# Adaptive-norm transformer block with latent attention and repeated top-two expert layers

A Trainium2 kernel in raw Bass, and a series of changes to it. Each change is traced through the code, then its result is given.

The kernel runs three blocks of per-engine programs: `prep` normalises and modulates the input and builds rotated query and key rows, `attention` computes masked softmax attention in 8 groups of 4 heads, and `ffn` runs 4 rounds of a four-expert layer over 4 chunks of 512 tokens. In `ffn` the tensor engine computes `up` and `down` for 256 (chunk, expert, quarter) steps, the scalar engine applies the activation, and the vector engine's `combine` adds a bias and weights each expert's output by its gate into one of two `part` slots. The gpsimd engine's `accumulate` adds `part` into `m.cur`. At the end `last` and `last_sum` multiply each chunk's sum by `m.gbd` into the PSUM tensors `plog` and `pcw`, `result` adds that to `m.x`, and the sync engine stores the chunk. Counting semaphores such as `part_ok`, `add_ok`, `last_ok` and `out_ok` order the engines.

## The inputs

The reference program's inputs, by name, type and shape:

~~~text
L0_attn_x: float32 [2, 1024, 128]
L0_attn_wq: float32 [128, 128]
L0_attn_w_down: float32 [128, 64]
L0_attn_wk_up: float32 [64, 128]
L0_attn_wv_up: float32 [64, 128]
L0_attn_wo: float32 [128, 128]
L0_ffn_Wg: float32 [4, 128, 4]
L0_ffn_bg: float32 [4, 4]
L0_ffn_W1: float32 [4, 128, 512]
L0_ffn_b1: float32 [4, 512]
L0_ffn_W2: float32 [4, 512, 128]
L0_ffn_b2: float32 [4, 128]
L0_c: float32 [2, 128]
L0_wmod: float32 [128, 768]
~~~

## The kernel

This version passes the check below. Parts that the changes do not touch are left out, as marked.

~~~python
import concourse.bass as bass
import numpy as np
from concourse import mybir
from contextlib import ExitStack
F32 = mybir.dt.float32
F32R = mybir.dt.float32r
BF16 = mybir.dt.bfloat16
I32 = mybir.dt.int32
ALU = mybir.AluOpType
ACT = mybir.ActivationFunctionType
AX = mybir.AxisListType
P = 128
B, T, E = 2, 1024, 128
NH, D = 16, 8
LAT = 64
NE, R, FF = 4, 4, 512
PAGE = 32
TOK = B * T
NT = TOK // P
CH = 512
NCH = TOK // CH
TPC = CH // P
JB = T // P
TPB = T // CH
HG = 4
NG = NH // HG
GROUPS = B * NG
SLOTS = 3
SCALE = float(D) ** -0.5
EPS = 1e-5
ROOT_GUESS = 1597463007
ROOT_STEPS = 3
Q_PIECE = [0, 0, 1]
K_PIECE = [0, 1, 0]
TERMS = len(Q_PIECE)
HROWS = 32
ROW_MAX = TERMS * D
ROW_PAGE = ROW_MAX + 2
ROW_END = ROW_PAGE + 4
NPAGE = T // PAGE
PPB = P // PAGE
MASKED = -3.0e38
UNITS = [
# ... lines 44 to 54 left out
NU = len(UNITS)
FIRST_UNIT = [0, 3]
LAST_UNIT = [2, NU - 1]
BINS = [
# ... lines 59 to 69 left out
PAIRS = HG // 2
NBINS = len(BINS) * PAIRS
LEAD = 4
TURN_AFTER = 2 * PAIRS
PARTS = 3
PAIR_HEADS = [2, 0]
BUSY, BUSY_LAST = 256, 3
BUSY_PREP, BUSY_START, BUSY_TURN = 5, 1, 1
BUSY_SHORT, BUSY_FULL = 2, 2
# ... lines 79 to 85 left out
SCORE_PIECES = [cut(ROW_PAGE, ROW_END, [(j, off, q0, nq, P if j // TPC == c else 0, True) for j, off, q0, nq in blocks])
                for c, blocks in UNITS]
BIN_PIECES = [cut(ROW_MAX, ROW_END, [(t, x * keys, k0, keys, P if k0 + keys == (t + 1) * P else 0, False)
                                     for x, (t, k0) in enumerate(blocks)])
              for blocks, keys, _, _ in BINS]
MOST_PIECES = max(len(p) for p in SCORE_PIECES + BIN_PIECES)
class Mem:
    def __init__(self, nc, stack):
        self.nc, self.stack = nc, stack
    def sb(self, name, shape, dt=F32):
        return self.stack.enter_context(self.nc.sbuf_tensor(name, shape, dt))
    def ps(self, name, shape, dt=F32):
        return self.stack.enter_context(self.nc.psum_tensor(name, shape, dt))
    def sem(self, name):
        return self.stack.enter_context(self.nc.semaphore(name))
def adaln_block(nc, w, out):
    with ExitStack() as stack:
        m = Mem(nc, stack)
        m.w, m.out = w, out
        m.qp = nc.dram_tensor("q_rows", (GROUPS, HG, HROWS, T), F32).ap()
        m.kp = nc.dram_tensor("k_rows", (GROUPS, HG, HROWS, T), F32).ap()
# ... lines 107 to 163 left out
def chunk_tiles(c):
    return slice(TPC * c, TPC * (c + 1))
# ... lines 166 to 177 left out
def prep(nc, m, l):
# ... lines 179 to 206 left out
    with nc.Block() as block:
        @block.sync
        def _(sp):
            x_dram = w["x"].rearrange("b (t p) e -> p (b t) e", p=P)
            for c in range(NCH):
                sp.dma_start(m.x[:, TPC * c:TPC * (c + 1), :], x_dram[:, TPC * c:TPC * (c + 1), :]).then_inc(in_x[c], 16)
                if c == 0:
                    for dst, name in ((wq, "wq"), (wd, "w_down"), (wk, "wk_up"), (wv, "wv_up")):
                        sp.dma_start(dst[:, :], w[name]).then_inc(in_w, 16)
            sp.dma_start(m.wo[:, :], w["wo"]).then_inc(m.in_wo, 16)
            for rows, dst in ((w["k_rows"], m.kp), (w["q_rows"], m.qp)):
                sp.dma_start(dst.rearrange("g h r t -> (g h) r t")[:, ROW_MAX:HROWS, :],
                             rows.rearrange("(a r) t -> a r t", a=1).broadcast_to([GROUPS * HG, HROWS - ROW_MAX, T]))\
                    .then_inc(in_rows, 16)
            for c in range(TPB):
                sp.wait_ge(piece0, 2 * (c + 1))
                sp.wait_ge(piece1, 2 * (c + 1))
                store_rows(sp, m, c)
            sp.wait_ge(in_rows, 32)
            sp.wait_ge(pieces_out, 16 * 2 * TPB * TERMS)
            load_group(sp, m, 0, 0)
            load_group(sp, m, 1, 1)
        @block.scalar
        def _(act):
            act.dma_start(ct[:, :], w["c"]).then_inc(in_c, 16)
            act.dma_start(wmod[:, :], w["wmod"]).then_inc(in_mod, 16)
            act.dma_start(m.ident[:, :], w["ident"]).then_inc(in_mod, 16)
            act.wait_ge(in_c, 16)
            nc.scalar.activation(ce[:, :], ct[:, :], ACT.Exp, scale=-1.0).then_inc(exp_c, 1)
            act.dma_start(cos[:, :], w["cos"]).then_inc(in_tab, 16)
            act.dma_start(sin[:, :], w["sin"]).then_inc(in_tab, 16)
            def hidden(c):
                b = c // 2
                act.wait_ge(turn_ok, c + 1)
                nc.scalar.activation(m.cur[:, c, :], turned[c % 2][:, :], ACT.Identity,
                                     bias=m.modc[:, 0, b:b + 1], scale=m.modc[:, 1, b:b + 1]).then_inc(h_ok, 1)
            def first_piece(c, side):
                act.wait_ge(rot, 2 * c + side + 1)
                nc.scalar.activation(pieces[side][:, c, 0, :], ro[side][:, c % 2, :], ACT.Copy).then_inc(piece0, 1)
            act.wait_ge(mod_read, 1)
            hidden(0)
            def values(c):
                b, j = c // 2, TPC * (c % 2)
                act.wait_ge(v_ok, c + 1)
                nc.scalar.activation(m.v[:, b * NG:(b + 1) * NG, j:j + TPC, :],
                                     pmod[:, :].rearrange("p (j g r) -> p g j r", j=TPC, g=NG),
                                     ACT.Copy).then_inc(v_sb, 1)
            for c in range(NCH + 1):
                if c < NCH:
                    act.wait_ge(lat_ok, c + 1)
                    nc.scalar.activation(lat[:, c % 2, :], plat[0:LAT, :], ACT.Copy).then_inc(lat_sb, 1)
                if c == 0:
                    values(c)
                if c + 1 < NCH:
                    hidden(c + 1)
                if c >= 1:
                    first_piece(c - 1, 0)
                    first_piece(c - 1, 1)
                if 1 <= c < NCH:
                    values(c)
        @block.gpsimd
        def _(pool):
            for c in range(NCH):
                for side in range(2):
                    pool.wait_ge(piece0, 2 * c + side + 1)
                    nc.gpsimd.tensor_tensor(pieces[side][:, c, 1, :], ro[side][:, c % 2, :], pieces[side][:, c, 0, :],
                                            ALU.subtract).then_inc(piece1, 1)
        @block.vector
        def _(v):
# ... lines 276 to 296 left out
            def rotate(c):
                tab = slice(CH * (c % 2), CH * (c % 2) + CH)
                for side, (ready, pp) in enumerate(((q_ok, pq), (k_ok, pk))):
# ... lines 300 to 305 left out
                    if c >= 2:
                        v.wait_ge(piece0, n - 3)
                        v.wait_ge(piece1, n - 3)
                    nc.vector.tensor_tensor(ro[side][:, c % 2, :], rc[side][:, :], rs[side][:, :], ALU.add).then_inc(rot, 1)
            v.wait_ge(exp_c, 1)
            link(nc.vector.tensor_scalar(ce[:, :], ce[:, :], 1.0, None, ALU.add))
            link(nc.vector.reciprocal(ce[:, :], ce[:, :]))
            nc.vector.tensor_tensor(sc[:, :], ct[:, :], ce[:, :], ALU.mult).then_inc(silu_c, 1)
            moments([0])
            normed(0)
# ... lines 316 to 338 left out
        def _(pe):
# ... lines 340 to 343 left out
            for b in range(B):
                mm = nc.tensor.matmul(pmod[:, E + b * E:E + (b + 1) * E], sc[:, b:b + 1].broadcast_to([P, P]),
                                      wmod[:, 2 * E:3 * E], start=True, stop=True)
            mm.then_inc(mods, 1)
            def turn(c):
                pe.wait_ge(xn_ok, c + 1)
                if c >= 2:
                    pe.wait_ge(h_ok, c - 1)
                for i in range(TPC):
                    mm = nc.tensor.transpose(turned[c % 2][:, i * P:(i + 1) * P], xn[:, TPC * c + i, :], m.ident[:, :])
                mm.then_inc(turn_ok, 1)
            turn(0)
            pe.wait_ge(swap_ok, 1)
            for c in range(NCH):
                pe.wait_ge(h_ok, c + 1)
                if c >= 1:
                    pe.wait_ge(lat_sb, c)
                nc.tensor.matmul(plat[0:LAT, :], wd[:, :], m.cur[:, c, :], start=True, stop=True).then_inc(lat_ok, 1)
                if c >= 1 and c + 1 < NCH:
                    turn(c + 1)
                if c >= 1:
                    pe.wait_ge(rot_read, 2 * c)
                nc.tensor.matmul(pq[0][:, :], wq[:, :], m.cur[:, c, :], start=True, stop=True)
                nc.tensor.matmul(pq[1][:, :], wqs[:, :], m.cur[:, c, :], start=True, stop=True).then_inc(q_ok, 1)
                pe.wait_ge(lat_sb, c + 1)
                nc.tensor.matmul(pk[0][:, :], wk[:, :], lat[:, c % 2, :], start=True, stop=True)
                nc.tensor.matmul(pk[1][:, :], wks[:, :], lat[:, c % 2, :], start=True, stop=True).then_inc(k_ok, 1)
                if c == 0:
                    pe.wait_ge(mod_read, 2)
                if c >= 1:
                    pe.wait_ge(v_sb, c)
                for i in range(TPC):
                    mm = nc.tensor.matmul(pmod[:, i * P:(i + 1) * P], lat[:, c % 2, i * P:(i + 1) * P], wv[:, :],
                                          start=True, stop=True)
                mm.then_inc(v_ok, 1)
                if c == 0:
                    turn(1)
            for _ in range(BUSY_PREP):
                nc.tensor.matmul(turned[0][:, :], m.ident[:, :], m.cur[:, 0, :], start=True, stop=True)
def attention(nc, m, l):
    ST_RING, PROBS, MX_RING = 3, 3, 2
# ... lines 385 to 407 left out
    CHAIN = 3
    STEPS = GROUPS * NU
    MAXIMA = NBINS * GROUPS + GROUPS
    FIRST_TILE = STEPS - NU - LEAD + 2
    heads, turned, added = [mx[:, i, 0, :] for i in range(2)], mx[:, 0, 1, 0:P], mx[:, 1, 1, 0:E]
    TILES = 3 * TPC
    NORM_STEP = 10
# ... lines 415 to 422 left out
    def turn_due(m_unit):
        g, u = divmod(m_unit, NU)
        return g - 1 if 1 <= g <= GROUPS and u == TURN_AFTER // PAIRS - 1 else None
    with nc.Block() as block:
        @block.sync
        def _(sp):
            def max_rows(g):
                s = g % SLOTS
                sp.wait_ge(bin_read, turn_at(g) + 1)
                for h in range(HG):
                    n = 2 * JB
                    sp.dma_start(m.qs[s][HROWS * h + ROW_MAX:HROWS * h + ROW_MAX + 2, :].bitcast(F32),
                                 mrow[n * h:n * (h + 1), :]).then_inc(mrow_in[s], 16)
            for c in range(TPB, NCH):
                store_rows(sp, m, c)
            load_group(sp, m, 2, 2)
            sp.dma_start(w1_raw[:, :, :], m.w["W1"].rearrange("e h f -> h e f")).then_inc(w_in, 16)
            sp.dma_start(w2_raw[:, :, :], m.w["W2"].rearrange("e (c f) h -> f (e c) h", f=P)).then_inc(w_in, 16)
            sp.dma_start(m.wg[:, 0:R, :], m.w["Wg"]).then_inc(small_in, 16)
            sp.dma_start(m.wg[:, R:R + 1, :], m.w["Wg"][:, R - 1:R, :]).then_inc(small_in, 16)
            sp.dma_start(m.bg[:, 0:R, :, :], m.w["bg"]).then_inc(small_in, 16)
            sp.dma_start(m.bg[:, R:R + 1, :, :], m.w["bg"][:, R - 1:R, :, :]).then_inc(small_in, 16)
            sp.dma_start(m.b1[:, :, :], m.w["b1"]).then_inc(small_in, 16)
            sp.dma_start(m.b2[:, :], m.w["b2"]).then_inc(small_in, 16)
            sp.dma_start(m.tri[:, :, :, :], m.w["tri"]).then_inc(small_in, 16)
            sp.wait_ge(m.pieces_out, 16 * NCH * 2 * TERMS)
            for g in range(GROUPS):
                max_rows(g)
                if g >= 1 and g + 2 < GROUPS:
                    sp.wait_ge(st_done, HG * NU * g)
                    load_group(sp, m, g + 2, (g + 2) % SLOTS)
            sp.wait_ge(small_in, 112)
        @block.gpsimd
        def _(pool):
# ... lines 457 to 507 left out
            pool.wait_ge(h_ok, 1)
            nc.gpsimd.tensor_copy(m.cur_hi[:, 0, :], m.cur[:, 0, :]).then_inc(hi_ok, 1)
            pool.wait_ge(hi_ok, 1)
            nc.gpsimd.tensor_tensor(m.cur_lo[:, 0, :], m.cur[:, 0, :], m.cur_hi[:, 0, :], ALU.subtract).then_inc(cur_ok, 1)
        @block.scalar
        def _(act):
            def exps(k, h):
                u = k % NU
                n = sum(b[3] for b in UNITS[u][1])
                act.wait_ge(st_done, HG * k + h + 1)
                if h == 0 and k >= PROBS:
                    act.wait_ge(pv_done, k + 1 - PROBS)
                nc.scalar.activation(probs[k % PROBS][:, h, 0:n], st[:, (HG * k + h) % ST_RING, 0:n], ACT.Exp,
                                     scale=SCALE).then_inc(exp_done, 1)
            def keep_output(k):
                g, u = divmod(k, NU)
                c = UNITS[u][0]
                act.wait_ge(pv_done, k + 1)
                nc.scalar.activation(m.ovs[:, g, c, :], ov[:, :], ACT.Copy).then_inc(ov_read, 1)
            def hidden():
                act.wait_ge(ht_ok, 1)
                nc.scalar.activation(m.cur[:, 0, :], heads[(NORM_STEP + 1) % 2], ACT.Identity,
                                     bias=m.modc[:, 3, 0:1], scale=m.modc[:, 4, 0:1]).then_inc(h_ok, 1)
            for k in range(STEPS):
                for h in range(HG):
                    exps(k, h)
                    if k == STEPS - 1 and h == 1:
                        hidden()
                if k >= 1 and (k - 1) % NU in LAST_UNIT:
                    keep_output(k - 1)
            keep_output(STEPS - 1)
        @block.vector
        def _(v):
            def read_bin(g, n):
# ... lines 542 to 547 left out
                nc.vector.tensor_reduce(mcol[g % 2][:, PAIR_HEADS[pair]:PAIR_HEADS[pair] + 2, slot:slot + step * (len(blocks) - 1) + 1:step],
                                        mx[:, at % MX_RING, :, 0:len(blocks) * keys].rearrange("p h (b k) -> p h b k", k=keys),
                                        AX.X, ALU.max, negate=True).then_inc(bin_read, 1)
            def keep_rows(g):
                at = turn_at(g)
# ... lines 553 to 582 left out
            def divide(t):
                v.wait_ge(heads_ok, t + 1)
                if t >= 2:
                    v.wait_ge(back_ok, t - 1)
                o = heads[heads_use(t) % 2].rearrange("p (h r) -> p h r", r=32)
                nc.vector.reciprocal(rec[:, t % 2, :, :], o[:, :, D:D + 1]).then_inc(rec_ok, 1)
                v.wait_ge(rec_ok, t + 1)
                nc.vector.tensor_tensor(att[:, t % 2, :, :], o[:, :, 0:D],
                                        rec[:, t % 2, :, :].broadcast_to([P, NH, D]), ALU.mult).then_inc(att_ok, 1)
            def keep_turned(t):
                v.wait_ge(back_ok, t + 1)
                if t >= 2:
                    v.wait_ge(add_ok, t - 1)
                nc.vector.tensor_copy(att_t[:, t % 2, :], turned).then_inc(att_sb, 1)
            def residual(t):
                v.wait_ge(add_ok, t + 1)
                nc.vector.tensor_tensor(m.x[:, t, :], m.x[:, t, :], added, ALU.add).then_inc(x_ok, 1)
                v.wait_ge(x_ok, t + 1)
                nc.vector.bn_stats(m.stats[:, t, :], m.x[:, t, :]).then_inc(stat_ok, 1)
# ... lines 602 to 608 left out
            for b in range(B):
                nc.vector.tensor_tensor(m.wog[:, b, :], m.wo[:, :], gt[:, b, :], ALU.mult).then_inc(wog_ok, 1)
                nc.vector.tensor_scalar(m.gbd[:, b, :], m.ident[:, :], bt[:, b:b + 1], None, ALU.mult)
            for step in range(TILES + 3):
# ... lines 613 to 623 left out
        def _(pe):
# ... lines 625 to 632 left out
            def score(k, h, x):
# ... lines 634 to 638 left out
                if x == len(SCORE_PIECES[u]) - 1:
                    mm.then_inc(st_done, 1)
            def bin_room(g, n):
                at = bin_at(g, n)
# ... lines 643 to 646 left out
            def bin_piece(g, n, x):
# ... lines 648 to 654 left out
                if x == len(BIN_PIECES[b]) - 1:
                    mm.then_inc(bin_full, 1)
            def fill_bin(g, n):
                bin_room(g, n)
# ... lines 659 to 671 left out
            def quad(k, pair):
                g, u = divmod(k + NU + LEAD, NU)
                n = PAIRS * u + pair
                if g >= GROUPS and pair == 1 and k < FIRST_TILE + 2:
                    keep_busy_late(k)
                if g < GROUPS:
                    bin_room(g, n)
                    if pair == 1:
                        keep_busy(k, bin_at(g, n) % MX_RING)
                score_room(k, 2 * pair + 1)
                for x in range(MOST_PIECES):
                    for h in (2 * pair, 2 * pair + 1):
                        if x < len(SCORE_PIECES[k % NU]):
                            score(k, h, x)
                    if g < GROUPS and x < len(BIN_PIECES[n // PAIRS]):
                        bin_piece(g, n, x)
            def weigh(k):
                g, u = divmod(k, NU)
                s = g % SLOTS
                c, blocks = UNITS[u]
                pe.wait_ge(exp_done, HG * (k + 1))
                if u == 0:
                    pe.wait_ge(vs_ok, g + 1)
                if u in FIRST_UNIT and 2 * g + c > 0:
                    pe.wait_ge(ov_read, 2 * g + c)
                for j, off, q0, nq in blocks:
                    for h in range(HG):
                        mm = nc.tensor.matmul(ov[32 * h:32 * h + 32, q0:q0 + nq],
                                              vs[s][:, j, h, :], probs[k % PROBS][:, h, off:off + nq],
                                              start=u in FIRST_UNIT, stop=u in LAST_UNIT,
                                              skip_group_check=True)
                mm.then_inc(pv_done, 1)
            def turn_maxima(g):
                at = turn_at(g)
                pe.wait_ge(mchain, CHAIN * (g + 1))
                pe.wait_ge(bin_read, at + 1 - MX_RING)
                nc.tensor.transpose(mx[0:HG * 2 * JB, at % MX_RING, 0, 0:P],
                                    mpc[:, :, :, :].rearrange("p h c t -> p (h c t)"),
                                    m.ident[:, :]).then_inc(bin_full, 1)
            def to_tokens(t):
                b, c, i = t // JB, t % JB // TPC, t % TPC
# ... lines 713 to 717 left out
                for hg in range(NG):
                    mm = nc.tensor.transpose(heads[heads_use(t) % 2][:, hg * P:(hg + 1) * P],
                                             m.ovs[:, b * NG + hg, c, i * P:(i + 1) * P], m.ident[:, :])
                mm.then_inc(heads_ok, 1)
            def back(t):
                pe.wait_ge(att_ok, t + 1)
                if t >= 1:
                    pe.wait_ge(att_sb, t)
                nc.tensor.transpose(turned, att[:, t % 2, :, :].rearrange("p h d -> p (h d)"),
                                    m.ident[:, :]).then_inc(back_ok, 1)
            def wo(t):
                if t == 0:
                    pe.wait_ge(wog_ok, B)
                pe.wait_ge(att_sb, t + 1)
                if t >= 1:
                    pe.wait_ge(x_ok, t)
                nc.tensor.matmul(added, att_t[:, t % 2, :], m.wog[:, t // JB, :], start=True, stop=True).then_inc(add_ok, 1)
            def normed():
                pe.wait_ge(xn_ok, TPC)
                pe.wait_ge(att_ok, NORM_STEP)
                for i in range(TPC):
                    mm = nc.tensor.transpose(heads[(NORM_STEP + 1) % 2][:, i * P:(i + 1) * P], xn[:, i, :], m.ident[:, :])
                mm.then_inc(ht_ok, 1)
            def project(step):
                if 0 <= step < TILES:
                    to_tokens(step)
                if step == NORM_STEP:
                    normed()
                if 1 <= step <= TILES:
                    back(step - 1)
                if 2 <= step <= TILES + 1:
                    wo(step - 2)
            for _ in range(BUSY_START):
                nc.tensor.matmul(ov[:, :], m.ident[:, :], m.cur[:, 0, :], start=True, stop=True)
            for unit in range(NU + LEAD):
                for pair in range(PAIRS):
                    fill_bin(unit // NU, PAIRS * (unit % NU) + pair)
                    nc.tensor.matmul(ov[:, 0:BUSY], m.ident[:, :], m.cur[:, 0, 0:BUSY], start=True, stop=True)
                if turn_due(unit) is not None:
                    turn_maxima(turn_due(unit))
                    for _ in range(BUSY_TURN):
                        nc.tensor.matmul(ov[:, :], m.ident[:, :], m.cur[:, 0, :], start=True, stop=True)
            for k in range(STEPS):
                quad(k, 0)
                project(k - FIRST_TILE)
                quad(k, 1)
                if k >= 1:
                    weigh(k - 1)
                else:
                    for _ in range(BUSY_FULL):
                        nc.tensor.matmul(ov[:, :], m.ks[0][:, 0:P], m.ks[0][:, 0:CH], start=True, stop=True)
                if turn_due(k + NU + LEAD) is not None:
                    turn_maxima(turn_due(k + NU + LEAD))
            for step in range(STEPS - FIRST_TILE, TILES + 2):
                project(step)
            weigh(STEPS - 1)
            for _ in range(BUSY_LAST):
                nc.tensor.matmul(st[:, 0, :], m.w1_hi[:, 0, 0:P], m.w1_hi[:, 0, :], start=True, stop=True)
def ffn(nc, m, l):
    Q = FF // P
    K = NE * Q
    CHUNKS = R * NCH
    N = CHUNKS * K
    AHEAD, RING = 3, 4
    m.gates = nc.dram_tensor("gate_rows", (2, NE * TPC, P), F32).ap()
    cur_hi, cur_lo, cwb = m.cur_hi, m.cur_lo, m.cwb
    gel = [l.sb(f"gel{i}", [P, CH]) for i in range(RING)]
    gel_hi = [l.sb(f"gel_hi{i}", [P, CH], F32R) for i in range(RING)]
    gel_lo = [l.sb(f"gel_lo{i}", [P, CH], F32R) for i in range(RING)]
    part = l.sb("part", [P, 2, CH])
    log = l.sb("log", [P, TPC, NE])
    ge, gt = l.sb("at_least", [P, TPC, NE, NE]), l.sb("above", [P, TPC, NE, NE])
# ... lines 790 to 808 left out
    LINKS = 10
    def split_step(n):
        return n // K, n % K // Q, n % Q
    FIRST = 3 * TPC
    TO_TOKENS = [6, 8, 12, 17]
    DIVIDE = [7, 9, 13, 18]
    BACK = [8, 14, 18, 22]
    TURNED = [9, 15, 19, 23]
    WO = [10, 16, 20, 24]
    RESIDUAL = [11, 17, 21, 25]
    GUESS = 26
    SCALED = {2: 5, 3: 29}
    LINKS_ROOT = 4 * ROOT_STEPS
    FIRST_COMBINE = 6
    NORMED = {1: 1, 2: 10, 3: 31}
    HIDDEN = {1: 2, 2: 11, 3: 32}
    START = {0: -1, 1: 4, 2: 15, 3: 33, 4: 44}
    RANKS, TANH, WEIGHTS = (1, 3, 4, 5), 6, 7
    LAST = 28
# ... lines 828 to 833 left out
    heads, turned, added = plog, pcw[:, 0:P], pcw[:, P:P + E]
    def last_bank(c):
        return pcw if c % 2 else plog
    with nc.Block() as block:
        @block.tensor
        def _(pe):
            def up(n):
                k, e, q = split_step(n)
                c = k % NCH
                if n % K == 0 and k >= 1:
                    pe.wait_ge(cur_ok, k)
                if n >= RING:
                    pe.wait_ge(gel_ok, n - RING + 1)
                f = slice(q * P, (q + 1) * P)
                h = hid[n % RING][:, :]
                nc.tensor.matmul(h, m.w1_hi[:, e, f], cur_hi[:, c, :], start=True, stop=False)
                nc.tensor.matmul(h, m.w1_hi[:, e, f], cur_lo[:, c, :], start=False, stop=False)
                nc.tensor.matmul(h, m.w1_lo[:, e, f], cur_hi[:, c, :], start=False, stop=True).then_inc(hid_ok, 1)
            def down(n):
                k, e, q = split_step(n)
                if q == 0 and NE * k + e >= 2:
                    pe.wait_ge(part_ok, NE * k + e - 1)
                pe.wait_ge(lo_ok, n + 1)
                o, x, first, last = y[e % 2][:, :], e * Q + q, q == 0, q == Q - 1
                nc.tensor.matmul(o, m.w2_hi[:, x, :], gel_hi[n % RING][:, :], start=first, stop=False)
                nc.tensor.matmul(o, m.w2_lo[:, x, :], gel_hi[n % RING][:, :], start=False, stop=False)
                nc.tensor.matmul(o, m.w2_hi[:, x, :], gel_lo[n % RING][:, :], start=False, stop=last).then_inc(y_ok, 1)
            def logits(k):
                r, c = divmod(k, NCH)
                if r >= 1:
                    pe.wait_ge(add_ok, NE * (k - NCH + 1))
                elif k >= 1:
                    pe.wait_ge(h_ok, k)
# ... lines 867 to 870 left out
                for i in range(TPC):
                    mm = nc.tensor.matmul(plog[:, i * NE:(i + 1) * NE], m.cur[:, c, i * P:(i + 1) * P],
                                          m.wg[:, r, :], start=True, stop=True)
                mm.then_inc(log_ok, 1)
            def turn(k):
                pe.wait_ge(cw_ok, k + 1)
                if k >= 1:
                    pe.wait_ge(cwt_ok, k)
                if k in (1, 2):
                    pe.wait_ge(x_ok, 1 if k == 1 else 4)
                nc.tensor.transpose(pcw[0:NE * TPC, 0:P], cw[:, :, :].rearrange("p e t -> p (e t)"),
                                    m.ident[:, :]).then_inc(turn_ok, 1)
            def normed(c):
                if c == 1:
                    pe.wait_ge(chain, 1)
                else:
                    pe.wait_ge(att_ok, 2 if c == 2 else 4)
                pe.wait_ge(xn_ok, TPC * c)
                for i in range(TPC):
                    mm = nc.tensor.transpose(plog[:, i * P:(i + 1) * P], m.xn[:, TPC * c + i, :], m.ident[:, :])
                mm.then_inc(ht_ok, 1)
            def to_tokens(i):
                if i in (0, 3):
                    pe.wait_ge(chain, LINKS * (1 if i == 0 else 2) + 1)
                elif i == 1:
                    pe.wait_ge(att_ok, 1)
                else:
                    pe.wait_ge(h_ok, 2)
                for hg in range(NG):
                    mm = nc.tensor.transpose(heads[:, hg * P:(hg + 1) * P],
                                             m.ovs[:, NG + hg, 1, i * P:(i + 1) * P], m.ident[:, :])
                mm.then_inc(heads_ok, 1)
            def back(i):
                pe.wait_ge(att_ok, i + 1)
                if i < 2:
                    pe.wait_ge(cwt_ok, i + 1)
                else:
                    pe.wait_ge(x_ok, i)
                nc.tensor.transpose(turned, m.att[:, i % 2, :, :].rearrange("p h d -> p (h d)"),
                                    m.ident[:, :]).then_inc(back_ok, 1)
            def wo(i):
                pe.wait_ge(att_sb, i + 1)
                nc.tensor.matmul(added, m.att_t[:, i % 2, :], m.wog[:, B - 1, :], start=True, stop=True).then_inc(wo_ok, 1)
            def last(c):
                pe.wait_ge(add_ok, NE * (CHUNKS - NCH + c + 1))
                if c == 0:
                    pe.wait_ge(gap_ok, CHUNKS)
                elif c == 1:
                    pe.wait_ge(cwt_ok, CHUNKS)
                else:
                    pe.wait_ge(out_ok, c - 1)
                for i in range(TPC):
                    mm = nc.tensor.matmul(last_bank(c)[:, i * P:(i + 1) * P], m.cur[:, c, i * P:(i + 1) * P],
                                          m.gbd[:, c // 2, :], start=True, stop=True)
                mm.then_inc(last_ok, 1)
            def last_sum():
                c = NCH - 1
                pe.wait_ge(add_ok, NE * CHUNKS - 1)
                pe.wait_ge(out_ok, c - 1)
                for i in range(TPC):
                    nc.tensor.matmul(last_bank(c)[:, i * P:(i + 1) * P], m.cur[:, c, i * P:(i + 1) * P],
                                     m.gbd[:, c // 2, :], start=i == 0, stop=False, skip_group_check=True)
                pe.wait_ge(part_ok, NE * CHUNKS)
                for i in range(TPC):
                    mm = nc.tensor.matmul(last_bank(c)[:, i * P:(i + 1) * P], part[:, (NE - 1) % 2, i * P:(i + 1) * P],
                                          m.gbd[:, c // 2, :], start=False, stop=True, skip_group_check=True)
                mm.then_inc(last_ok, 1)
            def events(n):
                for c, at in NORMED.items():
                    if at == n:
                        normed(c)
                for i in range(TPC):
                    if WO[i] == n:
                        wo(i)
                    if TO_TOKENS[i] == n:
                        to_tokens(i)
                    if BACK[i] == n:
                        back(i)
                for k in range(CHUNKS):
                    if start(k) == n:
                        logits(k)
                    if turn_step(k) == n:
                        turn(k)
                    if k >= CHUNKS - NCH and K * k + LAST == n:
                        last(k - (CHUNKS - NCH))
            for n in range(AHEAD):
                up(n)
                if n == 0:
                    logits(0)
            for n in range(N):
                if n + AHEAD < N:
                    up(n + AHEAD)
                events(n)
                down(n)
            last_sum()
        @block.scalar
        def _(act):
            def gelu(n):
                k, e, q = split_step(n)
                act.wait_ge(hid_ok, n + 1)
                if n >= RING:
                    act.wait_ge(y_ok, n - RING + 1)
                bias = m.b1[:, e, q:q + 1]
                nc.scalar.activation(gel[n % RING][:, :], hid[n % RING][:, :], ACT.Gelu_apprx_tanh, bias=bias)
                nc.scalar.activation(gel_hi[n % RING][:, :], hid[n % RING][:, :], ACT.Gelu_apprx_tanh,
                                     bias=bias).then_inc(gel_ok, 1)
            def tanh(k):
                act.wait_ge(gap_ok, k + 1)
                nc.scalar.activation(th[:, :, :], gap[:, :, :], ACT.Tanh).then_inc(th_ok, 1)
            def keep(k):
                act.wait_ge(turn_ok, k + 1)
                if k >= 1:
                    act.wait_ge(gate_out, 16 * k)
                nc.scalar.activation(cwt[:, :], pcw[0:NE * TPC, 0:P], ACT.Copy).then_inc(cwt_ok, 1)
            def hidden(c):
                b = c // 2
                act.wait_ge(ht_ok, c)
                nc.scalar.activation(m.cur[:, c, :], plog[:, :], ACT.Identity,
                                     bias=m.modc[:, 3, b:b + 1], scale=m.modc[:, 4, b:b + 1]).then_inc(h_ok, 1)
            def events(n):
                for c, at in HIDDEN.items():
                    if at == n:
                        hidden(c)
                for k in range(1, CHUNKS):
                    if start(k) + TANH == n:
                        tanh(k)
                for k in range(CHUNKS):
                    if keep_step(k) == n:
                        keep(k)
# ... lines 1000 to 1006 left out
        def _(v):
# ... lines 1008 to 1018 left out
            def ranks(k, stage):
# ... lines 1020 to 1028 left out
                if stage == 1:
                    tri = [m.tri[:, i:i + 1, :, :].broadcast_to([P, TPC, NE, NE]) for i in range(2)]
                    nc.vector.tensor_tensor(ge[:, :, :, :], ge[:, :, :, :], tri[0], ALU.mult)
                    link(nc.vector.tensor_tensor(gt[:, :, :, :], gt[:, :, :, :], tri[1], ALU.mult))
                    link(nc.vector.tensor_tensor(ge[:, :, :, :], ge[:, :, :, :], gt[:, :, :, :], ALU.add))
                if stage == 2:
                    link(nc.vector.tensor_reduce(rank[:, :, :], ge[:, :, :, :], AX.X, ALU.add))
                    nc.vector.tensor_scalar(half[:, :, :], rank[:, :, :], 1.5, 0.5, ALU.is_lt, ALU.mult)
                    link(nc.vector.tensor_scalar(hdiff[:, :, :], rank[:, :, :], 0.5, None, ALU.is_lt))
                if stage == 3:
                    link(nc.vector.tensor_tensor(hdiff[:, :, :], hdiff[:, :, :], half[:, :, :], ALU.subtract))
                    link(nc.vector.tensor_tensor(dl[:, :, :], hdiff[:, :, :], log[:, :, :], ALU.mult))
                    nc.vector.tensor_reduce(gap[:, :, :], dl[:, :, :], AX.X, ALU.add).then_inc(gap_ok, 1)
            def weights(k):
                link = linker(k, LINKS - 1)
                v.wait_ge(th_ok, k + 1)
                if k >= 1:
                    v.wait_ge(turn_ok, k)
                by_token = cw[:, :, :].rearrange("p e t -> p t e")
                link(nc.vector.tensor_tensor(by_token, hdiff[:, :, :], th[:, :, :].broadcast_to([P, TPC, NE]),
                                             ALU.mult))
                nc.vector.tensor_tensor(by_token, by_token, half[:, :, :], ALU.add).then_inc(cw_ok, 1)
            def combine(k, e):
                n = NE * k + e
                v.wait_ge(y_ok, Q * (n + 1))
                if e == 0:
                    v.wait_ge(gate_in[k % 2], 16 * (k // 2 + 1))
                if n >= 2:
                    v.wait_ge(add_ok, n - 1)
                nc.vector.scalar_tensor_tensor(out=part[:, e % 2, :], in0=y[e % 2][:, :], scalar=m.b2[:, e:e + 1],
                                               in1=cwb[k % 2][:, e, :], op0=ALU.add, op1=ALU.mult).then_inc(part_ok, 1)
            def result(c):
                v.wait_ge(last_ok, c + 1)
                xs = m.x[:, TPC * c:TPC * (c + 1), :]
                nc.vector.tensor_tensor(xs, xs, last_bank(c)[:, :].rearrange("p (t e) -> p t e", e=E),
                                        ALU.add).then_inc(out_ok, 1)
            def divide(i):
                v.wait_ge(heads_ok, i + 1)
                if i >= 2:
                    v.wait_ge(back_ok, i - 1)
                o = heads[:, :].rearrange("p (h r) -> p h r", r=32)
                nc.vector.reciprocal(m.rec[:, i % 2, :, :], o[:, :, D:D + 1]).then_inc(rec_ok, 1)
                v.wait_ge(rec_ok, i + 1)
                nc.vector.tensor_tensor(m.att[:, i % 2, :, :], o[:, :, 0:D],
                                        m.rec[:, i % 2, :, :].broadcast_to([P, NH, D]), ALU.mult).then_inc(att_ok, 1)
            def keep_turned(i):
                v.wait_ge(back_ok, i + 1)
                if i >= 2:
                    v.wait_ge(wo_ok, i - 1)
                nc.vector.tensor_copy(m.att_t[:, i % 2, :], turned).then_inc(att_sb, 1)
            def residual(i):
                t = FIRST + i
                v.wait_ge(wo_ok, i + 1)
                nc.vector.tensor_tensor(m.x[:, t, :], m.x[:, t, :], added, ALU.add).then_inc(x_ok, 1)
                v.wait_ge(x_ok, i + 1)
                nc.vector.bn_stats(m.stats[:, t, :], m.x[:, t, :]).then_inc(stat_ok, 1)
# ... lines 1085 to 1100 left out
            def events(n):
                for i in range(TPC):
                    if DIVIDE[i] == n:
                        divide(i)
                    if TURNED[i] == n:
                        keep_turned(i)
                    if RESIDUAL[i] == n:
                        residual(i)
                if n == GUESS:
                    root()
                for c, at in SCALED.items():
                    if at == n:
                        scale(c)
                for k in range(1, CHUNKS):
                    for stage, at in enumerate(RANKS):
                        if start(k) + at == n:
                            ranks(k, stage)
                    if start(k) + WEIGHTS == n:
                        weights(k)
                    if k >= CHUNKS - NCH and K * k + LAST == n - 1:
                        result(k - (CHUNKS - NCH))
# ... lines 1122 to 1136 left out
        def _(pool):
# ... lines 1138 to 1146 left out
            def parts(k):
                c = k % NCH
                if k < NCH:
                    pool.wait_ge(h_ok, k)
                nc.gpsimd.tensor_copy(cur_hi[:, c, :], m.cur[:, c, :]).then_inc(hi_ok, 1)
                pool.wait_ge(hi_ok, k)
                nc.gpsimd.tensor_tensor(cur_lo[:, c, :], m.cur[:, c, :], cur_hi[:, c, :],
                                        ALU.subtract).then_inc(cur_ok, 1)
            def accumulate(k, e):
                c, n = k % NCH, NE * k + e
                pool.wait_ge(part_ok, n + 1)
                if n >= 1:
                    pool.wait_ge(add_ok, n)
                nc.gpsimd.tensor_tensor(m.cur[:, c, :], m.cur[:, c, :], part[:, e % 2, :],
                                        ALU.add).then_inc(add_ok, 1)
            norm(2)
            parts(1)
            for k in range(CHUNKS):
                for e in range(NE):
                    if NE * k + e < NE * CHUNKS - 1:
                        accumulate(k, e)
                    if (k, e) == (0, 2):
                        parts(2)
                    if (k, e) == (1, 1):
                        norm(3)
                if k == 1:
                    parts(3)
                    parts(4)
                if 1 <= k and k + NCH < CHUNKS:
                    pool.wait_ge(add_ok, NE * (k + 1))
                    parts(k + NCH)
        @block.sync
        def _(sp):
            def spread(k):
                s = k % 2
                sp.wait_ge(cwt_ok, k + 1)
                if k >= 2:
                    sp.wait_ge(gate_in[s], 16 * (k // 2))
                sp.dma_start(m.gates[s], cwt[:, :]).then_inc(gate_out, 16)
                sp.wait_ge(gate_out, 16 * (k + 1))
                if k >= 2:
                    sp.wait_ge(part_ok, NE * (k - 1))
                sp.dma_start(cwb[s][:, :, :].rearrange("p e n -> p (e n)"),
                             m.gates[s].rearrange("(a r) p -> a (r p)", a=1).broadcast_to([P, NE * CH]))\
                    .then_inc(gate_in[s], 16)
            for k in range(CHUNKS):
                spread(k)
            for c in range(NCH):
                sp.wait_ge(out_ok, c + 1)
                sp.dma_start(m.out.rearrange("b (t p) e -> p (b t) e", p=P)[:, TPC * c:TPC * (c + 1), :],
                             m.x[:, TPC * c:TPC * (c + 1), :]).then_inc(stored, 16)
            sp.wait_ge(stored, 16 * NCH)
def constants():
    inv = 1.0 / 10000.0 ** (np.arange(0, D, 2, dtype=np.float32) / D)
    ang = np.outer(np.arange(T, dtype=np.float32), inv)
    pair = np.arange(P) % D // 2
    page = np.arange(T) // PAGE % PPB
    own = np.arange(PPB)[:, None]
    k_rows = np.zeros((HROWS - ROW_MAX, T), np.float32)
    k_rows[0:2] = 1.0
    k_rows[2:2 + PPB] = page[None, :] == own
    q_rows = np.zeros((HROWS - ROW_MAX, T), np.float32)
    q_rows[2:2 + PPB] = np.where(page[None, :] < own, MASKED, 0.0)
    j, e = np.arange(NE)[None, :], np.arange(NE)[:, None]
    return {
        "cos": np.ascontiguousarray(np.cos(ang).T[pair]),
        "sin": np.ascontiguousarray(np.sin(ang).T[pair]),
        "ident": np.eye(P, dtype=np.float32),
        "k_rows": k_rows,
        "q_rows": q_rows,
        "tri": np.broadcast_to(np.stack([j < e, j > e]).astype(np.float32), (P, 2, NE, NE)).copy(),
    }
_INS = {
    "x": "L0_attn_x", "wq": "L0_attn_wq", "w_down": "L0_attn_w_down", "wk_up": "L0_attn_wk_up",
    "wv_up": "L0_attn_wv_up", "wo": "L0_attn_wo", "Wg": "L0_ffn_Wg", "bg": "L0_ffn_bg", "W1": "L0_ffn_W1",
    "b1": "L0_ffn_b1", "W2": "L0_ffn_W2", "b2": "L0_ffn_b2", "c": "L0_c", "wmod": "L0_wmod",
}
def kernel(**inputs):
    import concourse.bacc as bacc
    from concourse.bass_utils import run_bass_kernel_spmd
    nc = bacc.Bacc("TRN2", target_bir_lowering=False, num_devices=1)
    arrays, dram = {}, {}
    given = {name: np.ascontiguousarray(inputs[full]) for name, full in _INS.items()}
# ... lines 1230 to 1234 left out
    for name, a in {**given, **constants()}.items():
        arrays[f"in_{name}"] = a
        dram[name] = nc.dram_tensor(f"in_{name}", a.shape, mybir.dt.from_np(a.dtype), kind="ExternalInput").ap()
    out = nc.dram_tensor("out", (B, T, E), F32, kind="ExternalOutput").ap()
# ... lines 1239 to 1241 left out
~~~

## The check

Each version is built for the chip and then run in the instruction-level simulator with its race detector on. The run must end, and the outputs must be finite and agree with the reference within bounds. A version can fail by a data race (a PSUM bank conflict among them), a semaphore race, a deadlock, NaN or inf, wrong values, a read of memory that it has not written, or a refusal by the build. The simulator fills memory that was never written with NaN and refuses most reads of bytes that still belong to an earlier tile.

## Change 1, to the kernel above

~~~diff
--- before.py
+++ after.py
@@ -923,18 +923,6 @@
                     mm = nc.tensor.matmul(last_bank(c)[:, i * P:(i + 1) * P], m.cur[:, c, i * P:(i + 1) * P],
                                           m.gbd[:, c // 2, :], start=True, stop=True)
                 mm.then_inc(last_ok, 1)
-            def last_sum():
-                c = NCH - 1
-                pe.wait_ge(add_ok, NE * CHUNKS - 1)
-                pe.wait_ge(out_ok, c - 1)
-                for i in range(TPC):
-                    nc.tensor.matmul(last_bank(c)[:, i * P:(i + 1) * P], m.cur[:, c, i * P:(i + 1) * P],
-                                     m.gbd[:, c // 2, :], start=i == 0, stop=False, skip_group_check=True)
-                pe.wait_ge(part_ok, NE * CHUNKS)
-                for i in range(TPC):
-                    mm = nc.tensor.matmul(last_bank(c)[:, i * P:(i + 1) * P], part[:, (NE - 1) % 2, i * P:(i + 1) * P],
-                                          m.gbd[:, c // 2, :], start=False, stop=True, skip_group_check=True)
-                mm.then_inc(last_ok, 1)
             def events(n):
                 for c, at in NORMED.items():
                     if at == n:
@@ -962,7 +950,7 @@
                     up(n + AHEAD)
                 events(n)
                 down(n)
-            last_sum()
+            last(NCH - 1)
         @block.scalar
         def _(act):
             def gelu(n):
@@ -1163,8 +1151,7 @@
             parts(1)
             for k in range(CHUNKS):
                 for e in range(NE):
-                    if NE * k + e < NE * CHUNKS - 1:
-                        accumulate(k, e)
+                    accumulate(k, e)
                     if (k, e) == (0, 2):
                         parts(2)
                     if (k, e) == (1, 1):
~~~

The change deletes `last_sum`, calls `last(NCH - 1)` in its place, and lets `accumulate` run for the final expert of the final chunk too. Two things are to be checked: whether the `add_ok` count that `last` waits for is reached only once `m.cur[:, NCH - 1, :]` holds the whole sum, and whether `result(1)` has finished reading `pcw` before `last(NCH - 1)` writes it.

`accumulate` now runs on gpsimd for 16 chunks of 4 experts, 64 calls, each adding one `part` slot into `m.cur[:, c, :]` and raising `add_ok` by one. Call n waits `pool.wait_ge(part_ok, n + 1)` and, from n = 1 on, `pool.wait_ge(add_ok, n)`, so the 64th increment belongs to (15, 3), whose chunk is 3. `last(3)` waits for `NE * (CHUNKS - NCH + c + 1)`, which is 4 * 16 = 64. The increment sits on the adding `tensor_tensor`, so the matmuls read `m.cur[:, 3, :]` with the final expert already in it, and that call is the last of the loop.

`last_bank(1)` and `last_bank(3)` are both `pcw`. `result` raises `out_ok` on the instruction that reads the bank, and `K * k + LAST == n - 1` puts `result(0)` at step 221 and `result(1)` at step 237, so a count of 2 means that `pcw` has been read. `last(3)` takes the `else` branch and waits for `c - 1` = 2. Its four matmuls write separate 128-column slices, each a complete sum, and `last_ok` reaches the 4 that `result(3)` awaits.

Verdict: it passes the check.

Result: the version passed the check.

## Change 2, to the kernel above

~~~diff
--- before.py
+++ after.py
@@ -930,11 +930,13 @@
                 for i in range(TPC):
                     nc.tensor.matmul(last_bank(c)[:, i * P:(i + 1) * P], m.cur[:, c, i * P:(i + 1) * P],
                                      m.gbd[:, c // 2, :], start=i == 0, stop=False, skip_group_check=True)
-                pe.wait_ge(part_ok, NE * CHUNKS)
                 for i in range(TPC):
+                    if i % 2 == 0:
+                        pe.wait_ge(part_ok, NE * CHUNKS + i // 2)
                     mm = nc.tensor.matmul(last_bank(c)[:, i * P:(i + 1) * P], part[:, (NE - 1) % 2, i * P:(i + 1) * P],
                                           m.gbd[:, c // 2, :], start=False, stop=True, skip_group_check=True)
-                mm.then_inc(last_ok, 1)
+                    if i % 2 == 1:
+                        mm.then_inc(last_ok, 1)
             def events(n):
                 for c, at in NORMED.items():
                     if at == n:
@@ -1055,13 +1057,18 @@
                     v.wait_ge(gate_in[k % 2], 16 * (k // 2 + 1))
                 if n >= 2:
                     v.wait_ge(add_ok, n - 1)
-                nc.vector.scalar_tensor_tensor(out=part[:, e % 2, :], in0=y[e % 2][:, :], scalar=m.b2[:, e:e + 1],
-                                               in1=cwb[k % 2][:, e, :], op0=ALU.add, op1=ALU.mult).then_inc(part_ok, 1)
+                W = CH if n + 1 < NE * CHUNKS else CH // 2
+                for x in range(0, CH, W):
+                    nc.vector.scalar_tensor_tensor(out=part[:, e % 2, x:x + W], in0=y[e % 2][:, x:x + W],
+                                                   scalar=m.b2[:, e:e + 1], in1=cwb[k % 2][:, e, x:x + W],
+                                                   op0=ALU.add, op1=ALU.mult).then_inc(part_ok, 1)
             def result(c):
-                v.wait_ge(last_ok, c + 1)
-                xs = m.x[:, TPC * c:TPC * (c + 1), :]
-                nc.vector.tensor_tensor(xs, xs, last_bank(c)[:, :].rearrange("p (t e) -> p t e", e=E),
-                                        ALU.add).then_inc(out_ok, 1)
+                W = TPC if c < NCH - 1 else TPC // 2
+                for x in range(0, TPC, W):
+                    v.wait_ge(last_ok, c + 1 + x // W)
+                    xs = m.x[:, TPC * c + x:TPC * c + x + W, :]
+                    nc.vector.tensor_tensor(xs, xs, last_bank(c)[:, x * P:(x + W) * P].rearrange("p (t e) -> p t e", e=E),
+                                            ALU.add).then_inc(out_ok, 1)
             def divide(i):
                 v.wait_ge(heads_ok, i + 1)
                 if i >= 2:
@@ -1192,10 +1199,13 @@
             for k in range(CHUNKS):
                 spread(k)
             for c in range(NCH):
-                sp.wait_ge(out_ok, c + 1)
-                sp.dma_start(m.out.rearrange("b (t p) e -> p (b t) e", p=P)[:, TPC * c:TPC * (c + 1), :],
-                             m.x[:, TPC * c:TPC * (c + 1), :]).then_inc(stored, 16)
-            sp.wait_ge(stored, 16 * NCH)
+                W = TPC if c < NCH - 1 else TPC // 2
+                for x in range(0, TPC, W):
+                    t = TPC * c + x
+                    sp.wait_ge(out_ok, c + 1 + x // W)
+                    sp.dma_start(m.out.rearrange("b (t p) e -> p (b t) e", p=P)[:, t:t + W, :],
+                                 m.x[:, t:t + W, :]).then_inc(stored, 16)
+            sp.wait_ge(stored, 16 * (NCH + 1))
 def constants():
     inv = 1.0 / 10000.0 ** (np.arange(0, D, 2, dtype=np.float32) / D)
     ang = np.outer(np.arange(T, dtype=np.float32), inv)
~~~

The change splits the final `combine`, the second matmul loop of `last_sum`, the final `result` and the final store into two halves of the columns. Two things are to be checked: whether every wait on `part_ok`, `last_ok` and `out_ok` matches the increments of the halves, and whether the first half's `result` reads `last_bank(c)` only while no matmul of `last_sum` writes that bank.

Only the `combine` with n = 63 takes W = 256. It raises `part_ok` to 64 and then 65, the two values awaited by `pe.wait_ge(part_ok, NE * CHUNKS + i // 2)`. `last(0)` to `last(2)` bring `last_ok` to 3, and the matmuls i = 1 and i = 3 bring it to 4 and 5. `result(3)` waits for 4 and 5 and raises `out_ok` to 4 and 5, and the split store waits for those. The counts match.

`last_bank(3)` is `pcw`, whose 512 fp32 columns fill one 2 KiB bank, and all four matmuls of the second loop write it. After i = 1 the vector engine may read columns 0 to 255. The tensor engine needs only `part_ok` at 65 to write columns 256 to 511 with i = 2 and i = 3, and no wait places those writes before or after the read. The columns differ, but the Trainium skill's page "PSUM — Partial Sum Buffer" states that two engines on one bank and quadrant collide even at disjoint columns. Both use all 128 partitions, so the read of `pcw` conflicts with the later matmuls.

Verdict: it fails with a data race.

Result: the version failed with a data race.

~~~text
PsumBankConflict: PSUM bank conflict (core 0): DVE READ(pcw) and the earlier PE WRITE(pcw) both use PSUM bank 7, partitions 0-31, and nothing orders them: the earlier instruction is PE instruction #3532 and engine DVE is only synchronized with PE instructions through #3530. Two engines may not access one 2048-byte PSUM bank within the same 32-partition quadrant at the same time, reads included and whether or not their bytes overlap (here partitions 0-127 on PE and 0-127 on DVE): the bank is one single-ported RAM per partition and the hardware does not arbitrate. On trn2 the NEFF runs to completion and NRT reports TRAINIUM_NC_ERROR_TYPE_PSUM_COLLISION (NRT_EXEC_COMPLETED_WITH_ERR, code 1004), a colliding read can return corrupted data and a colliding Activation or DVE write is mostly dropped; measured for every pairing of a PE write, an Activation read or write and a DVE read or write in one block, clean across quadrants and across banks. Order the two with a semaphore wait, or put them on different banks. (neuron-cc's scheduler fences such pairs, in a pass concourse does not run; Tile serializes the accesses to each PSUM bank.)
[cut]
~~~

## Change 3, to the kernel above

~~~diff
--- before.py
+++ after.py
@@ -1055,13 +1055,18 @@
                     v.wait_ge(gate_in[k % 2], 16 * (k // 2 + 1))
                 if n >= 2:
                     v.wait_ge(add_ok, n - 1)
-                nc.vector.scalar_tensor_tensor(out=part[:, e % 2, :], in0=y[e % 2][:, :], scalar=m.b2[:, e:e + 1],
-                                               in1=cwb[k % 2][:, e, :], op0=ALU.add, op1=ALU.mult).then_inc(part_ok, 1)
+                W = CH if n + 1 < NE * CHUNKS else CH // 2
+                for x in range(0, CH, W):
+                    nc.vector.scalar_tensor_tensor(out=part[:, e % 2, x:x + W], in0=y[e % 2][:, x:x + W],
+                                                   scalar=m.b2[:, e:e + 1], in1=cwb[k % 2][:, e, x:x + W],
+                                                   op0=ALU.add, op1=ALU.mult).then_inc(part_ok, 1)
             def result(c):
-                v.wait_ge(last_ok, c + 1)
-                xs = m.x[:, TPC * c:TPC * (c + 1), :]
-                nc.vector.tensor_tensor(xs, xs, last_bank(c)[:, :].rearrange("p (t e) -> p t e", e=E),
-                                        ALU.add).then_inc(out_ok, 1)
+                W = TPC if c < NCH - 1 else TPC // 2
+                for x in range(0, TPC, W):
+                    v.wait_ge(last_ok, c + 1 + x // W)
+                    xs = m.x[:, TPC * c + x:TPC * c + x + W, :]
+                    nc.vector.tensor_tensor(xs, xs, last_bank(c - x // W)[:, x * P:(x + W) * P].rearrange("p (t e) -> p t e", e=E),
+                                            ALU.add).then_inc(out_ok, 1)
             def divide(i):
                 v.wait_ge(heads_ok, i + 1)
                 if i >= 2:
@@ -1192,10 +1197,13 @@
             for k in range(CHUNKS):
                 spread(k)
             for c in range(NCH):
-                sp.wait_ge(out_ok, c + 1)
-                sp.dma_start(m.out.rearrange("b (t p) e -> p (b t) e", p=P)[:, TPC * c:TPC * (c + 1), :],
-                             m.x[:, TPC * c:TPC * (c + 1), :]).then_inc(stored, 16)
-            sp.wait_ge(stored, 16 * NCH)
+                W = TPC if c < NCH - 1 else TPC // 2
+                for x in range(0, TPC, W):
+                    t = TPC * c + x
+                    sp.wait_ge(out_ok, c + 1 + x // W)
+                    sp.dma_start(m.out.rearrange("b (t p) e -> p (b t) e", p=P)[:, t:t + W, :],
+                                 m.x[:, t:t + W, :]).then_inc(stored, 16)
+            sp.wait_ge(stored, 16 * (NCH + 1))
 def constants():
     inv = 1.0 / 10000.0 ** (np.arange(0, D, 2, dtype=np.float32) / D)
     ang = np.outer(np.arange(T, dtype=np.float32), inv)
~~~

The change splits the final `combine`, the final `result` and the final store into two halves, with `result` reading its second half from `last_bank(c - 1)`. Two things are to be checked: whether `last_sum` raises `last_ok` to `NCH + 1` and leaves the second half's sums in that bank, and whether its wait on `part_ok` covers all columns of `part` that it reads.

`last(0)` to `last(2)` bring `last_ok` to 3. `last_sum` is untouched: its single `mm.then_inc(last_ok, 1)` stands after the loop, on i = 3, so the count ends at 4. `result(3)` waits for 4 and then for 5. Its second half also reads `last_bank(2)`, which is `plog`, while all of `last_sum` writes `pcw`. This place fails, since the vector engine would stop at the wait for 5.

The other place is met earlier. `combine` with n = 63 now writes `part[:, 1, 0:256]` and raises `part_ok` to 64, then writes `part[:, 1, 256:512]` and raises it to 65. `last_sum` still has `pe.wait_ge(part_ok, NE * CHUNKS)`, which is 64, so its second loop starts after the first half. Matmuls i = 0 and i = 1 read columns 0 to 255, already written. Matmul i = 2 reads `part` columns 256 to 383 with no further wait, unordered against the second half's write. That read precedes i = 3, whose increment must come before the vector engine can reach its wait for 5, so the race on `part` comes first.

Verdict: it fails with a data race.

Result: the version failed with a data race.

~~~text
RaceCondition: Single-core race (core 0)
READ(part) without proper synchronization with prior op WRITE(part) which is DVE instruction #973, but this READ is only synchronized with DVE instructions through #972.
Prior Instruction I-9062 : DVE TensorScalarPtr out=[dt.float32@part_set+768:[[1024, 128], [1, 256]]] in=[dt.float32@y1_set+256:[[512, 128], [1, 256]], dt.float32@b2_sb_set+3:[[4, 128], [1, 1]], dt.float32@pieces_k_set+3840:[[4096, 128], [1, 256]]] op0=AluOpType.add reverse0=False op1=AluOpType.mult reverse1=False apply_transpose=False is_tensor_scalar_addr=False is_scalar_tensor_tensor=True is_tensor_tensor_scan=False negate_second_output=False  update:S[part_ok]++1
[cut]
~~~

## Change 4, on top of change 1

~~~diff
--- before.py
+++ after.py
@@ -763,9 +763,6 @@
                 quad(k, 1)
                 if k >= 1:
                     weigh(k - 1)
-                else:
-                    for _ in range(BUSY_FULL):
-                        nc.tensor.matmul(ov[:, :], m.ks[0][:, 0:P], m.ks[0][:, 0:CH], start=True, stop=True)
                 if turn_due(k + NU + LEAD) is not None:
                     turn_maxima(turn_due(k + NU + LEAD))
             for step in range(STEPS - FIRST_TILE, TILES + 2):
@@ -1043,13 +1040,18 @@
                     v.wait_ge(gate_in[k % 2], 16 * (k // 2 + 1))
                 if n >= 2:
                     v.wait_ge(add_ok, n - 1)
-                nc.vector.scalar_tensor_tensor(out=part[:, e % 2, :], in0=y[e % 2][:, :], scalar=m.b2[:, e:e + 1],
-                                               in1=cwb[k % 2][:, e, :], op0=ALU.add, op1=ALU.mult).then_inc(part_ok, 1)
+                W = CH if n + 1 < NE * CHUNKS else CH // 2
+                for x in range(0, CH, W):
+                    nc.vector.scalar_tensor_tensor(out=part[:, e % 2, x:x + W], in0=y[e % 2][:, x:x + W],
+                                                   scalar=m.b2[:, e:e + 1], in1=cwb[k % 2][:, e, x:x + W],
+                                                   op0=ALU.add, op1=ALU.mult).then_inc(part_ok, 1)
             def result(c):
-                v.wait_ge(last_ok, c + 1)
-                xs = m.x[:, TPC * c:TPC * (c + 1), :]
-                nc.vector.tensor_tensor(xs, xs, last_bank(c)[:, :].rearrange("p (t e) -> p t e", e=E),
-                                        ALU.add).then_inc(out_ok, 1)
+                W = TPC if c < NCH - 1 else TPC // 2
+                for x in range(0, TPC, W):
+                    v.wait_ge(last_ok, c + 1 + x // W)
+                    xs = m.x[:, TPC * c + x:TPC * c + x + W, :]
+                    nc.vector.tensor_tensor(xs, xs, last_bank(c - x // W)[:, x * P:(x + W) * P].rearrange("p (t e) -> p t e", e=E),
+                                            ALU.add).then_inc(out_ok, 1)
             def divide(i):
                 v.wait_ge(heads_ok, i + 1)
                 if i >= 2:
@@ -1151,7 +1153,8 @@
             parts(1)
             for k in range(CHUNKS):
                 for e in range(NE):
-                    accumulate(k, e)
+                    if NE * k + e < NE * CHUNKS - 1:
+                        accumulate(k, e)
                     if (k, e) == (0, 2):
                         parts(2)
                     if (k, e) == (1, 1):
@@ -1179,10 +1182,13 @@
             for k in range(CHUNKS):
                 spread(k)
             for c in range(NCH):
-                sp.wait_ge(out_ok, c + 1)
-                sp.dma_start(m.out.rearrange("b (t p) e -> p (b t) e", p=P)[:, TPC * c:TPC * (c + 1), :],
-                             m.x[:, TPC * c:TPC * (c + 1), :]).then_inc(stored, 16)
-            sp.wait_ge(stored, 16 * NCH)
+                W = TPC if c < NCH - 1 else TPC // 2
+                for x in range(0, TPC, W):
+                    t = TPC * c + x
+                    sp.wait_ge(out_ok, c + 1 + x // W)
+                    sp.dma_start(m.out.rearrange("b (t p) e -> p (b t) e", p=P)[:, t:t + W, :],
+                                 m.x[:, t:t + W, :]).then_inc(stored, 16)
+            sp.wait_ge(stored, 16 * (NCH + 1))
 def constants():
     inv = 1.0 / 10000.0 ** (np.arange(0, D, 2, dtype=np.float32) / D)
     ang = np.outer(np.arange(T, dtype=np.float32), inv)
~~~

The change removes the `BUSY_FULL` matmuls, skips the final `accumulate`, and halves the final `combine`, `result` and store, with `result` taking its second half from `last_bank(c - 1)`. Two things are to be checked: whether `add_ok` reaches the count that `last(NCH - 1)` awaits, and whether the tensor engine raises `last_ok` to `NCH + 1` with each half in the bank that `result` reads.

In the version it starts from, `accumulate` runs for all 64 pairs, each raising `add_ok` by one. The guard `if NE * k + e < NE * CHUNKS - 1:` now skips n = 63, so 63 calls remain. `last(3)` still waits for `NE * (CHUNKS - NCH + c + 1)`, which is 64. Gpsimd ends its adds with (15, 2), and the tensor engine stops in front of the matmuls of `last(3)`.

`last(0)` to `last(2)` have brought `last_ok` to 3. `result(3)` with W = 2 waits for 4 at x = 0, and that increment sits on the last matmul of `last(3)`, so the vector engine stops. `out_ok` stands at 3, and the sync engine waits for 4 before its first half-store. Sync waits for vector, vector for tensor, and tensor for an add that gpsimd has left out: a deadlock.

Behind it lies a second fault: `last(3)` raises `last_ok` once, to 4, while the second half waits for 5 and reads `plog`, not `pcw`. The wait for 4 comes first. The removed `BUSY_FULL` matmuls carry no increment.

Verdict: it deadlocks.

Result: the version deadlocked.

~~~text
DeadlockException: Deadlock detected!
simulate(): machine quiescent with 7 timeline(s) still parked — deadlock:
  Core 0: PE is stuck at I-6717 (EventSemaphore, just before kernel.py:920): addf_ok (Sem180) is 63 and must be >= 64. Everything found on this core that adds to it has run; PL I-9357 (TensorTensor, kernel.py:1150) is the last in program order.
  Core 0: ACT is stuck at I-9469 (EventSemaphore, just after kernel.py:960): barrier_Pool_Activation_PE_DVE_SP_release (Sem97) is 0 and must be >= 1. PL I-9478 (EventSemaphore) would add 4, but comes 1 instruction after I-9477, where PL is stuck.
  Core 0: DVE is stuck at I-9057 (TensorTensor, kernel.py:1053): last_ok (Sem185) is 3 and must be >= 4. PE I-6721 (Matmult, kernel.py:920) would add 1, but comes 4 instructions after I-6717, where PE is stuck.
[cut]
~~~

## Change 5, to the kernel above

~~~diff
--- before.py
+++ after.py
@@ -747,25 +747,17 @@
                     back(step - 1)
                 if 2 <= step <= TILES + 1:
                     wo(step - 2)
-            for _ in range(BUSY_START):
-                nc.tensor.matmul(ov[:, :], m.ident[:, :], m.cur[:, 0, :], start=True, stop=True)
             for unit in range(NU + LEAD):
                 for pair in range(PAIRS):
                     fill_bin(unit // NU, PAIRS * (unit % NU) + pair)
-                    nc.tensor.matmul(ov[:, 0:BUSY], m.ident[:, :], m.cur[:, 0, 0:BUSY], start=True, stop=True)
                 if turn_due(unit) is not None:
                     turn_maxima(turn_due(unit))
-                    for _ in range(BUSY_TURN):
-                        nc.tensor.matmul(ov[:, :], m.ident[:, :], m.cur[:, 0, :], start=True, stop=True)
             for k in range(STEPS):
                 quad(k, 0)
                 project(k - FIRST_TILE)
                 quad(k, 1)
                 if k >= 1:
                     weigh(k - 1)
-                else:
-                    for _ in range(BUSY_FULL):
-                        nc.tensor.matmul(ov[:, :], m.ks[0][:, 0:P], m.ks[0][:, 0:CH], start=True, stop=True)
                 if turn_due(k + NU + LEAD) is not None:
                     turn_maxima(turn_due(k + NU + LEAD))
             for step in range(STEPS - FIRST_TILE, TILES + 2):
~~~

The change removes from `attention` the filler matmuls into `ov` before and between the early `fill_bin` and `turn_maxima` calls and after the first `quad` pair. Two things are to be checked: whether `weigh` alone writes, with the right `start` flags, every element of `ov` that `keep_output` reads, and whether the remaining instructions are ordered by their own waits without the removed matmuls.

Every removed matmul stands before `weigh(0)`, which is issued at k = 1. `weigh(0)` has u = 0, in `FIRST_UNIT`, so its matmuls carry `start=True`, and its slices `ov[32 * h:32 * h + 32, ...]` for h = 0 to 3 touch all four quadrants. The Trainium skill's page "PSUM — Partial Sum Buffer" states that such a matmul clears the written-bits of the whole bank in its quadrants, so each column's first product overwrites whatever lay there, filler or unwritten bytes. For the columns, `keep_output` copies 512 per chunk, and the projections transpose all four 128-column slices into tokens. The kernel above, whose `weigh` is the same, gets all tokens right, so `weigh` supplies every column.

The removed lines contain no `wait_ge` and no `then_inc`, so each semaphore keeps its count and each wait its place. `turn_maxima` waits on `mchain` and `bin_read`, `weigh` on `exp_done`, `vs_ok` and `ov_read`, and `keep_output` on `pv_done`. Besides writing `ov`, the fillers read `m.ident`, `m.cur[:, 0, :]` and `m.ks[0]`; without them the later writers of those buffers have fewer readers to follow.

Verdict: it passes the check.

Result: the version passed the check.

## Change 6, on top of change 1

~~~diff
--- before.py
+++ after.py
@@ -923,6 +923,21 @@
                     mm = nc.tensor.matmul(last_bank(c)[:, i * P:(i + 1) * P], m.cur[:, c, i * P:(i + 1) * P],
                                           m.gbd[:, c // 2, :], start=True, stop=True)
                 mm.then_inc(last_ok, 1)
+            def last_sum():
+                c = NCH - 1
+                pe.wait_ge(add_ok, NE * CHUNKS - 1)
+                pe.wait_ge(out_ok, c)
+                for i in range(TPC):
+                    nc.tensor.matmul(last_bank(c - i // 2)[:, i * P:(i + 1) * P], m.cur[:, c, i * P:(i + 1) * P],
+                                     m.gbd[:, c // 2, :], start=i % 2 == 0, stop=False, skip_group_check=True)
+                for i in range(TPC):
+                    if i % 2 == 0:
+                        pe.wait_ge(part_ok, NE * CHUNKS + i // 2)
+                    mm = nc.tensor.matmul(last_bank(c - i // 2)[:, i * P:(i + 1) * P],
+                                          part[:, (NE - 1) % 2, i * P:(i + 1) * P],
+                                          m.gbd[:, c // 2, :], start=False, stop=True, skip_group_check=True)
+                    if i % 2 == 1:
+                        mm.then_inc(last_ok, 1)
             def events(n):
                 for c, at in NORMED.items():
                     if at == n:
@@ -950,7 +965,7 @@
                     up(n + AHEAD)
                 events(n)
                 down(n)
-            last(NCH - 1)
+            last_sum()
         @block.scalar
         def _(act):
             def gelu(n):
~~~

The change brings in a `last_sum` that adds `m.cur` and `part` products by halves into two banks, and calls it in place of `last(NCH - 1)`. Two things are to be checked: whether `combine` raises `part_ok` to `NE * CHUNKS + 1`, and whether `m.cur[:, c, :]` is stable while `last_sum` reads it and excludes the final `part`, given what `accumulate` does.

`combine` is unchanged and raises `part_ok` once per call, so its 64 calls end at 64. The second loop of `last_sum` waits for 64 at i = 0 and for 65 at i = 2. The second count is never reached, so the tensor engine would stop there. The four matmuls of the first loop stand ahead of both waits, and they read `m.cur[:, 3, :]`.

Those reads wait for `add_ok` at 63 and `out_ok` at 3. The version it starts from runs `accumulate` for all 64 pairs, so call (15, 3) is still due: it rewrites all 512 columns of `m.cur[:, 3, :]` after `part_ok` 64 and `add_ok` 63. `part_ok` 64 comes from `combine(15, 3)`, which waits for `y_ok` at 256, raised by `down(255)`, the tensor engine's work just before `last_sum`. The gpsimd write is thus ordered after `down(255)` and against nothing in `last_sum`. Reads and write of `cur` race, and a late read would also count the final expert twice. The race is met first because the reads precede the wait for 65.

Verdict: it fails with a data race.

Result: the version failed with a data race.

~~~text
RaceCondition: Single-core race (core 0)
WRITE(cur) without proper synchronization with prior op READ(cur) which is PE instruction #3525, but this WRITE is only synchronized with PE instructions through #3524.
Prior Instruction I-6720 :  PE Matmult wait:S[out_ok]>=3 out=[dt.float32@pcw_set:[[512, 128], [1, 128]]] in=[dt.float32@gb_diag_set+128:[[256, 128], [1, 128]], dt.float32@cur_set+1536:[[2048, 128], [1, 128]]] start_tensor_calc=True stop_tensor_calc=False tile_size=(128, 128) tile_position=(0, 0) 
Current Instruction I-9365 :  PL TensorTensor wait:S[addf_ok]>=63 out=[dt.float32@cur_set+1536:[[2048, 128], [1, 512]]] in=[dt.float32@cur_set+1536:[[2048, 128], [1, 512]], dt.float32@part_set+512:[[1024, 128], [1, 512]]] op=AluOpType.add  update:S[addf_ok]++1
~~~
